# Earlier routing work around the last attention block: transposes and logits of the first three batches rescheduled, expert naming split from slot placement

A Trainium2 kernel in raw Bass, reviewed for correctness before it was run.

## The reference

~~~python
import numpy as np
import jax
import jax.numpy as jnp
def _softmax(x, axis=-1):
    return jax.nn.softmax(x, axis=axis)
def _gelu(x):
    return jax.nn.gelu(x, approximate=True)
def _silu(x):
    return jax.nn.silu(x)
def _sigmoid(x):
    return jax.nn.sigmoid(x)
def _layernorm(x, axis=-1, eps=1e-05):
    m = jnp.mean(x, axis=axis, keepdims=True)
    v = jnp.var(x, axis=axis, keepdims=True)
    return (x - m) / jnp.sqrt(v + eps)
def _scatter_add(tgt, idx, src, axis=0):
    return tgt.at[idx].add(src)
def _segment_sum(src, seg, n):
    return jax.ops.segment_sum(src, seg, n)
kernel_name = 'mk_audio_tower_d1_tok_audfeat768_r4_405c2b'
def setup_inputs(seed: int=0):
    np.random.seed(seed)
    _w = jnp.asarray
    def _rec_inputs():
        import jax
        import jax.numpy as jnp
        _rk = jax.random.key(seed)
        x = -0.000222058 + 0.999998 * jax.random.normal(jax.random.fold_in(_rk, 1), (4, 1024, 192), jnp.float32)
        return x
    x = _rec_inputs()
    def _L0_tok_setup():
        import jax, jax.numpy as jnp
        import numpy as np
        B, S, D, K = (8, 1024, 192, 7)
        EPS = 1e-05
        key = jax.random.key(seed)
        k0, k1, k2, k3, k4 = jax.random.split(key, 5)
        return {'x': jax.random.normal(k0, (B, S, D), jnp.float32), 'w_dw': jax.random.normal(k1, (D, 1, K), jnp.float32) * 0.2, 'b_dw': jax.random.normal(k2, (D,), jnp.float32) * 0.02, 'w_pw': jax.random.normal(k3, (D, D, 1), jnp.float32) * 0.03, 'b_pw': jax.random.normal(k4, (D,), jnp.float32) * 0.02, 'gamma': jnp.ones((D,), jnp.float32), 'beta': jnp.zeros((D,), jnp.float32)}
    _L0_tok_all = _L0_tok_setup()
    _L0_tok_in = {k: v for k, v in _L0_tok_all.items() if k in ('w_dw', 'b_dw', 'w_pw', 'b_pw', 'gamma', 'beta')}
    del _L0_tok_all
    def _L0_attn_setup():
        import math
        import jax, jax.numpy as jnp
        import numpy as np
        D_MODEL = 192
        NUM_HEADS = 12
        NUM_KV_HEADS = 12
        FEATURE_DIM = 16
        HEAD_DIM = D_MODEL // NUM_KV_HEADS
        EPS = 1e-12
        R2 = math.sqrt(2.0)
        RD = math.sqrt(FEATURE_DIM)
        RRD = math.sqrt(RD)
        def taylor_exp(x):
            b, h, l, f = x.shape
            x2 = (x[..., :, None] * x[..., None, :]).reshape(b, h, l, f * f) / R2
            ones = jnp.ones((b, h, l, 1), dtype=x.dtype)
            return jnp.concatenate([ones, x / RRD, x2 / RD], axis=-1)
        key = jax.random.key(seed)
        k0, k1, k2, k3, k4 = jax.random.split(key, 5)
        B, L = (1, 128)
        hidden_states = jax.random.normal(k0, (B, L, D_MODEL), dtype=jnp.float32)
        s = 0.02
        Wq = jax.random.normal(k1, (FEATURE_DIM * NUM_HEADS, D_MODEL), dtype=jnp.float32) * s
        Wk = jax.random.normal(k2, (FEATURE_DIM * NUM_KV_HEADS, D_MODEL), dtype=jnp.float32) * s
        Wv = jax.random.normal(k3, (NUM_KV_HEADS * HEAD_DIM, D_MODEL), dtype=jnp.float32) * s
        Wo = jax.random.normal(k4, (D_MODEL, NUM_HEADS * HEAD_DIM), dtype=jnp.float32) * s
        return {'hidden_states': hidden_states, 'Wq': Wq, 'Wk': Wk, 'Wv': Wv, 'Wo': Wo}
    _L0_attn_all = _L0_attn_setup()
    _L0_attn_in = {k: v for k, v in _L0_attn_all.items() if k in ('Wq', 'Wk', 'Wv', 'Wo')}
    del _L0_attn_all
    def _L0_ffn_setup():
        import jax, jax.numpy as jnp
        import numpy as np
        B, N, D, E = (2, 512, 192, 8)
        H = 4 * D
        TARGET_SPARSITY = 0.6
        K_KEEP = int(N * (1.0 - TARGET_SPARSITY))
        V_MAX, FEAT_CLAMP, ETA = (3.0, 10.0, 1.0)
        def _bk_gii(v):
            dr, di = (v, jnp.full_like(v, -ETA))
            def cf(reverse):
                init = (jnp.full((v.shape[0],), 1e+18, v.dtype), jnp.zeros((v.shape[0],), v.dtype))
                def step(c, d):
                    ar, ai = c
                    drr, dii = d
                    den = ar * ar + ai * ai
                    out = (drr - ar / den, dii + ai / den)
                    return (out, out)
                _, (r, i) = jax.lax.scan(step, init, (dr.T, di.T), reverse=reverse)
                return (r.T, i.T)
            ar, ai = cf(False)
            br, bi = cf(True)
            cr, ci = (ar + br - dr, ai + bi - di)
            den = cr * cr + ci * ci
            return (cr / den, -ci / den)
        key = jax.random.key(seed)
        ks = jax.random.split(key, 8)
        s = 0.02
        return {'x': jax.random.normal(ks[0], (B, N, D), jnp.float32), 'Wg': jax.random.normal(ks[1], (D, E), jnp.float32) * s, 'bg': jnp.zeros((E,), jnp.float32), 'W1': jax.random.normal(ks[2], (E, D, H), jnp.float32) * s, 'b1': jnp.zeros((E, H), jnp.float32), 'W2': jax.random.normal(ks[3], (E, H, D), jnp.float32) * s, 'b2': jnp.zeros((E, D), jnp.float32), 'Wv': jax.random.normal(ks[4], (D,), jnp.float32) * s, 'bv': jnp.zeros((), jnp.float32), 'Wm': jax.random.normal(ks[5], (D,), jnp.float32) * s, 'bm': jnp.zeros((), jnp.float32), 'Wo': jax.random.normal(ks[6], (2, D), jnp.float32) * s, 'bo': jnp.zeros((D,), jnp.float32), 'bk_scale': jnp.ones((), jnp.float32)}
    _L0_ffn_all = _L0_ffn_setup()
    _L0_ffn_in = {k: v for k, v in _L0_ffn_all.items() if k in ('Wg', 'bg', 'W1', 'b1', 'W2', 'b2', 'Wv', 'bv', 'Wm', 'bm', 'Wo', 'bo', 'bk_scale')}
    del _L0_ffn_all
    return {'x': x, 'L0_tok_w_dw': _L0_tok_in['w_dw'], 'L0_tok_b_dw': _L0_tok_in['b_dw'], 'L0_tok_w_pw': _L0_tok_in['w_pw'], 'L0_tok_b_pw': _L0_tok_in['b_pw'], 'L0_tok_gamma': _L0_tok_in['gamma'], 'L0_tok_beta': _L0_tok_in['beta'], 'L0_attn_Wq': _L0_attn_in['Wq'], 'L0_attn_Wk': _L0_attn_in['Wk'], 'L0_attn_Wv': _L0_attn_in['Wv'], 'L0_attn_Wo': _L0_attn_in['Wo'], 'L0_ffn_Wg': _L0_ffn_in['Wg'], 'L0_ffn_bg': _L0_ffn_in['bg'], 'L0_ffn_W1': _L0_ffn_in['W1'], 'L0_ffn_b1': _L0_ffn_in['b1'], 'L0_ffn_W2': _L0_ffn_in['W2'], 'L0_ffn_b2': _L0_ffn_in['b2'], 'L0_ffn_Wv': _L0_ffn_in['Wv'], 'L0_ffn_bv': _L0_ffn_in['bv'], 'L0_ffn_Wm': _L0_ffn_in['Wm'], 'L0_ffn_bm': _L0_ffn_in['bm'], 'L0_ffn_Wo': _L0_ffn_in['Wo'], 'L0_ffn_bo': _L0_ffn_in['bo'], 'L0_ffn_bk_scale': _L0_ffn_in['bk_scale']}
def reference(x, L0_tok_w_dw, L0_tok_b_dw, L0_tok_w_pw, L0_tok_b_pw, L0_tok_gamma, L0_tok_beta, L0_attn_Wq, L0_attn_Wk, L0_attn_Wv, L0_attn_Wo, L0_ffn_Wg, L0_ffn_bg, L0_ffn_W1, L0_ffn_b1, L0_ffn_W2, L0_ffn_b2, L0_ffn_Wv, L0_ffn_bv, L0_ffn_Wm, L0_ffn_bm, L0_ffn_Wo, L0_ffn_bo, L0_ffn_bk_scale):
    import jax
    import jax.numpy as jnp
    def _L0_tok_ref(x, w_dw, b_dw, w_pw, b_pw, gamma, beta):
        import jax, jax.numpy as jnp
        import numpy as np
        B, S, D, K = (8, 1024, 192, 7)
        EPS = 1e-05
        d = w_dw.shape[0]
        h = jnp.transpose(x, (0, 2, 1))
        h = jax.lax.conv_general_dilated(h, w_dw, window_strides=(1,), padding='SAME', dimension_numbers=('NCH', 'OIH', 'NCH'), feature_group_count=d) + b_dw[None, :, None]
        h = jnp.einsum('od,bds->bos', w_pw[:, :, 0], h) + b_pw[None, :, None]
        h = jax.nn.relu(h)
        h = jax.lax.reduce_window(h, -jnp.inf, jax.lax.max, (1, 1, 2), (1, 1, 2), 'VALID')
        h = jnp.transpose(h, (0, 2, 1))
        y = jnp.real(jnp.fft.fft2(h))
        mu = jnp.mean(y, axis=-1, keepdims=True)
        var = jnp.var(y, axis=-1, keepdims=True)
        return (y - mu) * jax.lax.rsqrt(var + EPS) * gamma + beta
    def _L0_attn_ref(hidden_states, Wq, Wk, Wv, Wo):
        import math
        import jax, jax.numpy as jnp
        import numpy as np
        D_MODEL = 192
        NUM_HEADS = 12
        NUM_KV_HEADS = 12
        FEATURE_DIM = 16
        HEAD_DIM = D_MODEL // NUM_KV_HEADS
        EPS = 1e-12
        R2 = math.sqrt(2.0)
        RD = math.sqrt(FEATURE_DIM)
        RRD = math.sqrt(RD)
        def taylor_exp(x):
            b, h, l, f = x.shape
            x2 = (x[..., :, None] * x[..., None, :]).reshape(b, h, l, f * f) / R2
            ones = jnp.ones((b, h, l, 1), dtype=x.dtype)
            return jnp.concatenate([ones, x / RRD, x2 / RD], axis=-1)
        b, l, _ = hidden_states.shape
        q = (hidden_states @ Wq.T).reshape(b, l, NUM_HEADS, FEATURE_DIM).transpose(0, 2, 1, 3)
        k = (hidden_states @ Wk.T).reshape(b, l, NUM_KV_HEADS, FEATURE_DIM).transpose(0, 2, 1, 3)
        v = (hidden_states @ Wv.T).reshape(b, l, NUM_KV_HEADS, HEAD_DIM).transpose(0, 2, 1, 3)
        q = taylor_exp(q)
        k = taylor_exp(k)
        kv = k[..., None, :] * v[..., :, None]
        kv = jnp.cumsum(kv, axis=2)
        num = jnp.einsum('bhlD,bhldD->bhld', q, kv)
        den = jnp.einsum('bhlD,bhlD->bhl', q, jnp.cumsum(k, axis=2)) + EPS
        y = num / den[..., None]
        y = y.transpose(0, 2, 1, 3).reshape(b, l, NUM_HEADS * HEAD_DIM)
        return y @ Wo.T
    def _L0_ffn_ref(x, Wg, bg, W1, b1, W2, b2, Wv, bv, Wm, bm, Wo, bo, bk_scale):
        import jax, jax.numpy as jnp
        import numpy as np
        B, N, D, E = (2, 512, 192, 8)
        H = 4 * D
        TARGET_SPARSITY = 0.6
        K_KEEP = int(N * (1.0 - TARGET_SPARSITY))
        V_MAX, FEAT_CLAMP, ETA = (3.0, 10.0, 1.0)
        def _bk_gii(v):
            dr, di = (v, jnp.full_like(v, -ETA))
            def cf(reverse):
                init = (jnp.full((v.shape[0],), 1e+18, v.dtype), jnp.zeros((v.shape[0],), v.dtype))
                def step(c, d):
                    ar, ai = c
                    drr, dii = d
                    den = ar * ar + ai * ai
                    out = (drr - ar / den, dii + ai / den)
                    return (out, out)
                _, (r, i) = jax.lax.scan(step, init, (dr.T, di.T), reverse=reverse)
                return (r.T, i.T)
            ar, ai = cf(False)
            br, bi = cf(True)
            cr, ci = (ar + br - dr, ai + bi - di)
            den = cr * cr + ci * ci
            return (cr / den, -ci / den)
        probs = jax.nn.softmax(x @ Wg + bg, axis=-1)
        top_p = jnp.max(probs, axis=-1)
        comb = jax.nn.one_hot(jnp.argmax(probs, -1), E, dtype=x.dtype) * top_p[..., None]
        h = jax.nn.gelu(jnp.einsum('bnd,edh->ebnh', x, W1) + b1[:, None, None, :])
        y = jnp.einsum('ebnh,ehd->ebnd', h, W2) + b2[:, None, None, :]
        ffn_out = jnp.einsum('ebnd,bne->bnd', y, comb)
        v = jnp.clip(ffn_out @ Wv + bv, -V_MAX, V_MAX)
        scores = jax.nn.sigmoid(x @ Wm + bm)
        thr = jax.lax.top_k(scores, K_KEEP)[0][:, -1]
        mask = (scores >= thr[:, None]).astype(x.dtype)
        gr, gi = _bk_gii(v)
        feats = jnp.clip(jnp.stack([gr, gi], -1) * mask[..., None], -FEAT_CLAMP, FEAT_CLAMP)
        return ffn_out + bk_scale * (feats @ Wo + bo)
    h = _L0_tok_ref(x, L0_tok_w_dw, L0_tok_b_dw, L0_tok_w_pw, L0_tok_b_pw, L0_tok_gamma, L0_tok_beta)
    h = h + _L0_attn_ref(_layernorm(h, axis=-1), L0_attn_Wq, L0_attn_Wk, L0_attn_Wv, L0_attn_Wo)
    h = h + _L0_ffn_ref(_layernorm(h, axis=-1), L0_ffn_Wg, L0_ffn_bg, L0_ffn_W1, L0_ffn_b1, L0_ffn_W2, L0_ffn_b2, L0_ffn_Wv, L0_ffn_bv, L0_ffn_Wm, L0_ffn_bm, L0_ffn_Wo, L0_ffn_bo, L0_ffn_bk_scale)
    return h
_drawn_inputs = setup_inputs
def setup_inputs(seed=0):
    import zlib
    import numpy as np
    out = dict(_drawn_inputs(seed))
    spreads = {'L0_tok_gamma': (1.0, 0.2),
     'L0_tok_beta': (0.0, 0.1),
     'L0_ffn_bg': (0.0, 0.601),
     'L0_ffn_b1': (0.0, 0.8),
     'L0_ffn_b2': (0.0, 0.445),
     'L0_ffn_bo': (0.0, 0.1)}
    factors = {'L0_attn_Wq': 8.0,
     'L0_attn_Wk': 8.0,
     'L0_attn_Wv': 5.44,
     'L0_attn_Wo': 5.75,
     'L0_ffn_W1': 3.888,
     'L0_ffn_W2': 3.597,
     'L0_ffn_Wv': 28.667,
     'L0_ffn_Wm': 8.0,
     'L0_ffn_Wo': 8.0}
    for name, (base, spread) in spreads.items():
        noise = np.random.default_rng([zlib.crc32(name.encode()), seed]).standard_normal(out[name].shape)
        drawn = base * np.exp(spread * noise) if base else spread * noise
        out[name] = jnp.asarray(drawn.astype(out[name].dtype))
    for name, factor in factors.items():
        out[name] = (out[name] * factor).astype(out[name].dtype)
    return out
~~~

## The kernel before

This version passed the check below.

Parts that the change does not touch are left out, as marked.

~~~python
from contextlib import ExitStack
import concourse.bass as bass
from concourse import mybir
P = 128
F32 = mybir.dt.float32
I32 = mybir.dt.int32
BF16 = mybir.dt.bfloat16
ALU = mybir.AluOpType
ACT = mybir.ActivationFunctionType
AX = mybir.AxisListType.X
B, S, D = 4, 1024, 192
DC = D // 2
DL = D - 128
TAPS = 7
HALO = TAPS // 2
N = S // 2
NT = N // P
TT = B * NT
NC = D // 2 + 1
NS = D // 2 - 1
NF = NT // 2
QT = N // 4
HEADS, HD = 12, 16
QUAD = 32
HG = HEADS // 4
HR = HD + 1
HC4 = 4 * HR
PAIR = 2
BLOCKS = (((0, 0),), ((1, 0),), ((2, 0), (3, N // 2)))
UNITS = [(g, blocks, pair) for g in range(HG) for blocks in BLOCKS for pair in range(2)]
NU = len(UNITS)
PER_GROUP = NU // HG
HEAD_OF = [0, 2, 4, 6, 1, 3, 5, 7, 8, 10, 9, 11]
TWICE = [8, 9, 10, 11, 9, 8, 11, 10]
Q_OF, K_OF = (0, 0, 1), (2, 4, 3)
KEY_BLOCKS = 3
# ... lines 37 to 42 left out
E, HID = 8, 768
HC = HID // P
UPS = HC // 2
SLOT_TILES = TT + E - 1
EARLY = TT - NT
SURE = -(-(EARLY * P - E * (P - 1)) // P)
PASSES = (slice(0, EARLY), slice(EARLY, TT))
KEEP = int(N * (1.0 - 0.6))
LCH = 32
CH = N // LCH
GR = 4
SL = LCH // GR
LEVELS = CH.bit_length() - 1
GROUP_SCALE = 2.0 ** -7
ROW = D + 4
ROUTE = slice(D + 1, D + 4)
EPS_LN = 1e-5
EPS_ATTN = 2e-12
V_MAX, CLAMP = 3.0, 10.0
MAGIC = float(0x5F3759DF)
RSQRT_ROUNDS = 3
class Steps:
# ... lines 65 to 70 left out
    def settle(self, but=0):
        self.eng.wait_ge(self.sem, self.count - but)
    def then(self, ins):
        self.mark(ins)
# ... lines 75 to 78 left out
def build(nc, t):
    with ExitStack() as ctx:
        def sb(name, shape, dt=F32):
            return ctx.enter_context(nc.sbuf_tensor(name, shape, dt))
        def sem(name):
            return ctx.enter_context(nc.semaphore(name))
        ring = [ctx.enter_context(nc.psum_tensor(f"ring{i}", [P, 2, 512], F32)) for i in range(2)]
        upper = ctx.enter_context(nc.psum_tensor("upper", [P, 4, 512], F32))
# ... lines 87 to 235 left out
        sums_of = [ring[0][:, 0, :], ring[0][:, 1, :], ring[1][:, 0, :], ring[1][:, 1, :],
                   att[0], att[1], att[2], misc]
        scan_tab = xn[:].rearrange("p t d -> p (t d)")[:, 0:LEVELS * P + LEVELS * 16 + B * CH + P]
        shift = [scan_tab[:, P * i:P * i + P] for i in range(LEVELS)]
# ... lines 240 to 242 left out
        def dram(name, shape, dt=F32):
            return nc.dram_tensor(name, shape, dt, kind="Internal").ap()
# ... lines 245 to 274 left out
        pre_copied = sem("prefix_copied")
        pt_done, pt_copied = sem("prefix_by_dim"), sem("prefix_by_dim_copied")
        s_done = sem("scores_done")
        sq_done = sem("squared")
# ... lines 279 to 281 left out
        tok_done = sem("attention_by_token")
        o_ready = sem("attention_normalised")
        back_done, back_copied = sem("attention_turned_back"), sem("attention_turned_back_copied")
        wo_done = sem("attention_projected")
        attn_added = sem("attention_added")
        x2_ready = sem("x2_ready")
        dve_step, pool_step, act_step = sem("dve_step"), sem("pool_step"), sem("act_step")
        ones_rows = sem("bias_rows_ready")
        t2_done, t2_copied = sem("x2_transposed"), sem("x2T_copied")
        lg_done = sem("logits_done")
        nd_ready, ex_ready, sc_ready = sem("logits_shifted"), sem("exp_ready"), sem("score_ready")
        oh_ready, cnt_done = sem("one_hot_ready"), sem("counts_done")
        pos_ready, te_ready = sem("positions_ready"), sem("tile_experts_ready")
        s_fill, s_scatter = sem("slots_filled"), [sem("first_tokens_scattered"), sem("last_tokens_scattered")]
        mask_ready, mt_done, mt_copied = sem("mask_ready"), sem("mask_transposed"), sem("mask_t_copied")
        s_mask = sem("mask_in_lanes")
        st_done, st_copied = sem("scores_transposed"), sem("score_t_copied")
        s_sc_out, s_sc_in = sem("scores_stored"), sem("scores_spread")
        s_w1a, s_w1b, s_w2 = sem("w1a_loaded"), sem("w1b_loaded"), sem("w2_loaded")
# ... lines 301 to 320 left out
        CONV = [(wdw, "w_dw"), (vec2, "vec2"), (ident, "ident")]
        FRONT = [(wpw, "w_pw"), (dft_c, "dft_c"), (cos_n, "cos_n"), (sin_n, "sin_n")]
        ATTN = [(gamma, "gamma"), (beta, "beta"), (wqk, "wqk"), (wv, "wv"),
                (wo, "wo"), (kmask, "kmask"), (tile_id, "tile_id"), (pref, "pref"), (steps, "steps"), (ones, "ones")]
        MOE = [(tri_strict, "tri_strict"), (rev, "rev"), (thr, "thr"), (tidx, "tidx"), (wgm, "wgm"),
               (wvrow, "wvrow"), (bvcol, "bvcol"), (onecol, "onecol"), (scale3, "scale3"), (token_row, "token_row"),
               (b1t, "b1t")]
        TILE_PAIRS = (SLOT_TILES - 1) // 2
        LAST_PAIR = TILE_PAIRS - 1
        assert SLOT_TILES % 2 == 1
        IN_DRAM = SLOT_TILES - 2
        assert SURE == 5 and SURE % 2 == 1
        WARM_START, WARM_CONV, WARM_FOLD = 26, 26, 20
        WARM_PROJECT, WARM_EXPERTS, WARM_FEATURES, WARM_ROWS = 56, 32, 14, 10
# ... lines 335 to 354 left out
        def _(sp):
            def load(dst, name, s):
                sp.dma_start(dst if isinstance(dst, bass.AP) else dst[:], t[name]).then_inc(s, 16)
            def load_x(b):
                if b > 0:
                    sp.wait_ge(tap_sums_done, min(b, 2))
                    sp.wait_ge(conv_done, 2 * b)
                sp.dma_start(xin[:, 0, HALO:HALO + S], t["x"][b, 0:P, :]).then_inc(s_x, 16)
# ... lines 363 to 423 left out
            sp.dma_start(wof, t["wof"]).then_inc(s_wof, 16)
            sp.wait_ge(lg_done, B)
            sp.dma_start(x2T[0:B * CH, 0, 0:2 * P + 4], t["row_tab"]).then_inc(s_rows, 16)
            sp.wait_ge(s_ys[0], 16 * TILE_PAIRS)
            sp.wait_ge(s_ys[1], 16 * (TILE_PAIRS - 1))
            sp.dma_start(v_raw[0:B * CH, :], v_lanes, allow_slow_non_contiguous=True).then_inc(s_lane, 16)
            sp.wait_ge(mt_copied, 1)
            sp.dma_start(mask_l[:], mask_t[:]).then_inc(s_mask, 16)
            sp.wait_ge(s_ys[0], 16 * (TILE_PAIRS + 1))
            sp.wait_ge(s_ys[1], 16 * TILE_PAIRS)
            sp.wait_ge(t2_done, B)
            for b in range(B):
                sp.dma_start(x2_all[:, NT * b:NT * b + NT, 0:D],
                             ffn_dram[N * b:N * b + N, 0:D].rearrange("(n p) d -> p n d", p=P)
                             ).then_inc(s_ffn[b], 16)
            store_out(sp, 0)
            sp.wait_ge(s_out, 16 * 2 * B)
        @block.gpsimd
        def _(pool):
            minus_one = pool.to_reg(-1.0)
# ... lines 444 to 466 left out
            for n, tiles in enumerate(PASSES):
                pool.wait_ge(x2_ready, (B - 1, B)[n])
                pool.wait_ge(pos_ready, n + 1)
                for i in range(tiles.start, tiles.stop):
                    nc.gpsimd.indirect_dma_start(xs_dram, bass.IndirectOffsetOnAxis(pos_i[:, i:i + 1], 0),
                                                 x2_all[:, i, :], None).then_inc(s_scatter[n], 16)
            def store_slots(i, slot):
                if i == IN_DRAM:
# ... lines 475 to 483 left out
        def _(act):
# ... lines 485 to 492 left out
                nc.scalar.activation(gh[:, :, 0:D], ring[0][:, :, 0:D], ACT.Copy).then_inc(gh_copied, 1)
                act.wait_ge(row_done, b + 1)
                if b > 0:
                    act.wait_ge(xn_ready, b)
                    act.wait_ge(xt_done, 2 * b)
                nc.scalar.activation(y[:, 0:2, 0:NC], ring4[1][:, 0:2, NS:D], ACT.Copy).then_inc(a_copied, 1)
                nc.scalar.activation(xn[:, 0:2, 0:NS], ring4[1][:, 0:2, 0:NS], ACT.Copy).then_inc(a_copied, 1)
            def attend(b):
                if b == B - 1:
                    for done in range(B - 1):
                        turned(done)
                if b == 0:
                    act.wait_ge(s_wa, 16 * len(ATTN))
                act.wait_ge(pt_done, b + 1)
                if b > 0:
                    act.wait_ge(ot_copied, HG * b)
                nc.scalar.activation(prefT[:].rearrange("p g t -> p (g t)"), misc[:, 480:480 + HG * NT], ACT.Copy
                                     ).then_inc(pt_copied, 1)
                for n in range(NU):
                    act.wait_ge(s_done, NU * b + n + 1)
                    if n == 0 and b > 0:
                        act.wait_ge(wo_done, b)
                    if n >= 4 or b > 0:
                        act.wait_ge(av_done, NU * b + n - 3)
                    nc.scalar.activation(squares(n), score_bank(b, n)[:, :, 0:unit_width(n)], ACT.Square,
                                         bias=ones[:, 0:1], scale=0.25).then_inc(sq_done, 1)
                    if b == B - 1 and n == 3:
                        exponents(0)
            def turned_back(b):
                act.wait_ge(back_done, 2 * b + 2)
                nc.scalar.activation(att_T, back_bank, ACT.Copy).then_inc(back_copied, 1)
            def project(b):
                if b == 0:
                    copy_taps(1)
                if b > 0:
                    act.wait_ge(v_done, b)
# ... lines 529 to 543 left out
                                     scale=kmask[:, 1:2]).then_inc(qk_copied, 1)
                act.wait_ge(v_done, b + 1)
                if b == 0:
                    act.wait_ge(zeroed, 2)
                else:
                    act.wait_ge(av_done, NU * b)
                nc.scalar.activation(va[:, :, :, 0:HD],
                                     ring4[1][:, :, 0:D].rearrange("p t (h d) -> p t h d", d=HD),
                                     ACT.Copy).then_inc(v_copied, 1)
                if b > 0:
                    turned_back(b - 1)
                act.wait_ge(pre_done, b + 1)
                nc.scalar.activation(pref[0:NT, :].rearrange("p (h d) -> p h d", d=QUAD)[:, :, 0:HR],
                                     misc[0:NT, 2 * P:2 * P + HG * HC4].rearrange("p (h d) -> p h d", d=HR), ACT.Copy
                                     ).then_inc(pre_copied, 1)
            for dst, name in CONV:
                act.dma_start(dst[:], t[name]).then_inc(s_wc, 16)
            act.wait_ge(s_wc, 16 * len(CONV))
            nc.scalar.activation(gh[:, 0, 0:TAPS], wdw[:, 0, :], ACT.Identity, bias=vec2[:, 0, 1:2]
                                 ).then_inc(act_step, 1)
            def copy_taps(n):
                act.wait_ge(tap_sums_done, n + 1)
                nc.scalar.activation(conv_s, att[n], ACT.Identity, bias=vec2[:, 0, 1:2]).then_inc(tap_sums_copied, 1)
            copy_taps(0)
            def exponents(n):
                act.wait_ge(nd_ready, n + 1)
                nc.scalar.activation(ex[:, PASSES[n], :], ex[:, PASSES[n], :], ACT.Exp).then_inc(ex_ready, 1)
            def turned(b):
                act.wait_ge(t2_done, b + 1)
                if b >= 2:
                    act.wait_ge(lg_done, b - 1)
                nc.scalar.activation((xnT, x2T)[b % 2][0:DC, :, :], turn_bank(b)[0:DC, :, :],
                                     ACT.Copy).then_inc(t2_copied, 1)
            order(front, project, attend)
            turned_back(B - 1)
            turned(B - 1)
            def copy_slots(i, slot):
                act.wait_ge(xst_done, i + 1)
                ahead(act, up_done, i - 1)
                nc.scalar.activation(xsT[slot][:], att[slot][:, 0:2 * P].rearrange("p (c n) -> p c n", c=2),
                                     ACT.Copy).then_inc(xst_copied, 1)
            def gelu(i, slot):
# ... lines 586 to 609 left out
        def _(dve):
# ... lines 611 to 651 left out
            def pool(b):
                V = nc.vector
# ... lines 654 to 671 left out
            def untangle(b):
# ... lines 673 to 682 left out
                st.then(nc.vector.tensor_tensor(y[:, :, 1:NC - 1], y[:, :, 1:NC - 1], sine, ALU.subtract))
            def sums(b, g):
                dve.wait_ge(pt_copied, b + 1)
                dve.wait_ge(av_done, NU * b + PER_GROUP * (g + 1))
                nc.vector.tensor_tensor(oT[:, g, :].rearrange("p (t n) -> p t n", n=P),
                                        att[g % 2].rearrange("p (t n) -> p t n", n=P),
                                        prefT[:, g, :, None].to_broadcast([P, NT, P]), ALU.add).then_inc(ot_copied, 1)
            def normalise(b):
# ... lines 691 to 700 left out
                if b > 0:
                    sums(b - 1, 0)
                layernorm(lambda i: h_all[:, NT * b + i, :], lambda i: xn[:, i, :])
                nc.vector.tensor_copy(nz[:, 0:1], xn[:, 0, 0:1]).then_inc(xn_ready, 1)
            def front(b):
# ... lines 706 to 715 left out
                else:
                    sums(b - 1, 1)
                    if b < B - 1:
                        convolve(b + 1)
                    sums(b - 1, 2)
            def project(b):
                if b > 0:
                    divide(b - 1)
                if b == B - 1:
                    add_attended(b - 1)
                    normalise_again(b - 1)
            def attend(b):
                if b == B - 1:
                    choose(0)
                    place(0)
                    for g in range(HG):
                        sums(b, g)
            def normalise_again(b):
                layernorm(lambda i: h_all[:, NT * b + i, :], lambda i: x2_all[:, NT * b + i, 0:D])
                nc.vector.tensor_copy(nz[:, 0:1], x2_all[:, NT * b, 0:1]).then_inc(x2_ready, 1)
            def divide(b):
                dve.wait_ge(tok_done, b + 1)
                st.then(nc.vector.reciprocal(rden[:].rearrange("p g t q -> p g (t q)"),
                                             by_token[:, :, :, :, HD].rearrange("p g t q -> p g (t q)")))
                for g in range(HG):
                    nc.vector.tensor_tensor(attended[:, g, :, :, :], by_token[:, g, :, :, 0:HD],
                                            rden[:, g, :, :, None].to_broadcast([P, NT, 4, HD]), ALU.mult
# ... lines 743 to 748 left out
            V = nc.vector
# ... lines 750 to 752 left out
            def choose(n):
                tiles = PASSES[n]
                shape = [P, tiles.stop - tiles.start, E]
                dve.wait_ge(s_wm, 16 * len(MOE))
                dve.wait_ge(lg_done, (B - 1, B)[n])
                dve.wait_ge(pt_copied, B)
                st.then(V.tensor_copy(lg[:, tiles, :], misc[:, 0:16 * TT].rearrange(
                    "p (t e) -> p t e", e=16)[:, tiles, 0:E + 1]))
# ... lines 761 to 769 left out
            def place(n):
# ... lines 771 to 814 left out
                st.then(V.tensor_tensor(beyond, beyond, wide_t(step), ALU.mult))
                st.then(V.tensor_tensor(found, found, beyond, ALU.add))
                st.then(V.tensor_tensor(found, found, oh[:, tiles, :], ALU.mult))
                st.then(V.tensor_reduce(pos[:, tiles], found, AX, ALU.add))
                st.then(V.tensor_copy(pos_i[:, tiles], pos[:, tiles]))
                dve.wait_ge(ex_ready, n + 1)
                st.mark(V.tensor_copy(x2_all[:, tiles, ROUTE], token_row[:, tiles, :]))
                st.then(V.tensor_reduce(mx[:, tiles], ex[:, tiles, :], AX, ALU.add))
                V.reciprocal(x2_all[:, tiles, D], mx[:, tiles]).then_inc(pos_ready, 1)
                te_all, te_known, over_f, over_8 = (te[:, k, :] for k in range(4))
                at_tile = lambda ap: ap[:, :, None].to_broadcast([1, SLOT_TILES + 1, E])
                passed = wide[0:1, 0:(SLOT_TILES + 1) * E].rearrange("p (t e) -> p t e", e=E)
                if n == 0:
                    st.then(V.scalar_tensor_tensor(base2, full, -float(P), tot, ALU.mult, ALU.add))
                    st.mark(V.tensor_copy(more, base2))
                    st.mark(V.tensor_scalar(room_end, frac_base, float(P), None, ALU.add))
                    st.then(V.tensor_tensor(base2, base2, frac_base, ALU.add))
                    st.then(V.tensor_tensor(passed, at_tile(tidx), ends[0:1, None, :].to_broadcast(
                        [1, SLOT_TILES + 1, E]), ALU.is_ge))
# ... lines 834 to 836 left out
                    st.then(V.tensor_scalar(over_8, tidx[:], eight[0:1, 0:1], None, ALU.subtract))
                    st.then(V.scalar_tensor_tensor(te_known, over_f, float(E), te_known, ALU.min, ALU.add))
                    st.then(V.scalar_tensor_tensor(te_known, passed[:, :, E - 1], -float(E), te_known, ALU.mult,
                                                   ALU.add))
                    st.then(V.tensor_scalar(te_all, over_8, 0.0, -float(E), ALU.is_ge, ALU.mult))
                    st.then(V.tensor_tensor(te_known, te_known, te_all, ALU.add))
                else:
# ... lines 844 to 846 left out
                    st.then(V.tensor_tensor(te_all, te_all, te_known, ALU.add))
                    V.tensor_scalar(te_i[:, SURE:], te_all[:, SURE:], float(E - 1), None, ALU.min).then_inc(te_ready, 1)
            st.then(nc.vector.memset(nz[:], 0.0))
            st.mark(nc.vector.memset(pooled[:, 0, N // 2:], 0.0))
# ... lines 851 to 855 left out
            nc.vector.memset(gh[:, 0, D:D + NC], 0.0).then_inc(gh_zeroed, 1)
            for m in (xnT, x2T):
                nc.vector.memset(m[DC:DC + 1, :, :], 1.0).then_inc(ones_rows, 1)
            dve.wait_ge(s_wc, 16 * len(CONV))
            st.settle()
            nc.vector.tensor_tensor(taps, ident[:, None, :].to_broadcast([P, TAPS, P]),
                                    wdw[:, 1, :, None].to_broadcast([P, TAPS, P]), ALU.mult
                                    ).then_inc(taps_ready, 1)
# ... lines 864 to 880 left out
            def copy_out(i, slot, pair):
# ... lines 882 to 884 left out
                out = ys[slot][:, 0:D]
                V.tensor_tensor(out, att[2][:, 0:D], b2[:, bass.ds(e * D, D)], ALU.add
                                ).then_inc(ys_copied, 1)
                dve.wait_ge(ys_copied, i + 1)
# ... lines 889 to 908 left out
            dve.wait_ge(s_w1a, 16)
            dve.wait_ge(s_done, NU * B)
            divide(B - 1)
            dve.wait_ge(s_w1b, 16)
            fetch_w1(0, 0)
            fetch_w1(1, 1)
            add_attended(B - 1)
            normalise_again(B - 1)
            choose(1)
            fetch_w1(2, 0)
            place(1)
            dve.wait_ge(s_meta[0], 16)
            dve.wait_ge(s_w2, 32)
            dve.wait_ge(te_ready, 2)
            for i in range(SLOT_TILES - 1):
                if i == SURE:
                    dve.wait_ge(s_meta[1], 16)
                    dve.wait_ge(s_sc_in, 16)
                copy_out(i, i % 2, i // 2)
                if i + 3 < SLOT_TILES:
                    fetch_w1(i + 3, (i + 3) % 2)
                if i >= SURE and i - SURE < TT:
                    count_higher(i - SURE)
                if i == 0:
# ... lines 933 to 948 left out
            half = B * CH
            lanes = att[1][:, 256:256 + LCH]
            st.mark(V.tensor_scalar(v2[0:half, :], lanes[0:half, :], bvcol[0:half, 0:1], -V_MAX, ALU.add, ALU.max))
            st.then(V.tensor_scalar(v2[half:P, :], lanes[half:P, ::-1], bvcol[half:P, 0:1], -V_MAX,
                                    ALU.add, ALU.max))
            by_group = v2[:].rearrange("p (g l) -> p g l", g=GR)
            st.mark(V.tensor_scalar(vv[:, :, :, 0], by_group, V_MAX, -1.0, ALU.min, ALU.mult))
            st.then(V.tensor_scalar(vv[:, :, :, 1], by_group, V_MAX, None, ALU.min))
            for l in range(SL):
                new, one, two = qq[:, l + 2, :, :, :], qq[:, l + 1, :, :, :], qq[:, l, :, :, :]
# ... lines 959 to 982 left out
            for i in range(LEVELS):
                dve.wait_ge(lm_ready, i + 1)
                dve.wait_ge(lm_shifted, i + 1)
                shifted = (att[0], misc)[i % 2][:, 16 * i:16 * i + 16].rearrange("p (k j) -> p k j", j=4)
                times(lm[(i + 1) % 2][:], lm[i % 2][:], shifted).then_inc(lm_ready, 1)
                dve.wait_ge(s_ffn[i], 16)
                hb = h_all[:, NT * i:NT * i + NT, :]
                st.mark(V.tensor_tensor(hb, hb, x2_all[:, NT * i:NT * i + NT, 0:D], ALU.add))
            dve.wait_ge(s_wof, 16)
            dve.wait_ge(s_rows, 16)
# ... lines 993 to 996 left out
            dve.wait_ge(start_done, 1)
            lane_start = att[0][:, 64:68]
            st.mark(V.tensor_copy(start[:, 0, :, :].rearrange("p s c -> p (s c)"), lane_start))
            st.then(V.tensor_tensor(gp[:, 0:GR - 1, :, :], gm[:, 0:GR - 1, :, :],
# ... lines 1001 to 1056 left out
        def _(pe):
            def keep_clock(n, bank=att[2]):
                for _ in range(n):
                    nc.tensor.matmul(bank[:, 0:2 * P], idle[:, 0:P], idle[:], start=True, stop=True)
# ... lines 1061 to 1111 left out
            def project(b):
# ... lines 1113 to 1127 left out
                            last = nc.tensor.matmul(out[:, h, 2 * P * i:2 * P * i + 2 * P],
                                                    wqk[rows_of(h), 1, 2 * r + i, :], xT_short[rows_of(h), :],
                                                    start=False, stop=(i == 1))
                    last.then_inc(qk_done, 1)
                pe.wait_ge(qk_copied, KEY_BLOCKS * b + 1)
                by_tile([ring4[1][:, i, 0:D] for i in range(NT)], xT, wv, v_done)
                if b > 0:
                    turn_attended(b - 1)
                    pe.wait_ge(qk_copied, KEY_BLOCKS * b + 3)
                    turn_back(b - 1)
                else:
                    keep_clock(8, misc)
                pe.wait_ge(v_copied, b + 1)
                for j in range(NT):
                    last = nc.tensor.matmul(misc[0:NT, 2 * P:2 * P + HG * HC4], steps[:, j, :],
                                            va[:, j, :, 0:HR], start=(j == 0), stop=(j == NT - 1))
                last.then_inc(pre_done, 1)
                if b == B - 1:
                    output(b - 1)
            def prefix_by_dim(b):
                pe.wait_ge(pre_copied, b + 1)
                for g in range(HG):
                    at = 480 + NT * g
                    last = nc.tensor.matmul(misc[:, at:at + NT], pref[0:NT + 1, P * g:P * g + P], tile_id[0:NT + 1, :],
                                            start=True, stop=True)
                last.then_inc(pt_done, 1)
            def turn_attended(b):
                pe.wait_ge(ot_copied, HG * (b + 1))
                for g in range(HG):
                    for i in range(NT):
                        last = nc.tensor.transpose(att[g][:, P * i:P * i + P], oT[:, g, P * i:P * i + P], ident[:])
                last.then_inc(tok_done, 1)
            def turned_chunks(out, rows, done):
                for i in range(NT):
                    last = nc.tensor.transpose(out[:, 0, P * i:P * i + P], rows[:, i, 0:P], ident[:])
                last.then_inc(done, 1)
                for i in (0, 2, 1, 3):
                    last = nc.tensor.matmul(out[rows_of(i // 2), 1, P * (i % 2):P * (i % 2) + P], rows[:, i, P:D],
                                            ident[:], start=True, stop=True)
                last.then_inc(done, 1)
            def by_tile(out, chunks, w, done):
                for i in range(NT):
                    nc.tensor.matmul(out[i], chunks[:, P * i:P * i + P], w[:, 0, :], start=(i % 2 == 0), stop=False)
                for i in (0, 2, 1, 3):
                    rows, at = rows_of(i // 2), N + P * (i % 2)
                    last = nc.tensor.matmul(out[i], chunks[rows, at:at + P], w[rows, 1, :],
                                            start=False, stop=(i % 2 == 1))
                last.then_inc(done, 1)
            def turn_back(b):
                pe.wait_ge(o_ready, HG * (b + 1))
                turned_chunks(ring[0], att_tok, back_done)
            def output(b):
                pe.wait_ge(back_copied, b + 1)
                by_tile([projected[:, i // 2, i % 2, :] for i in range(NT)], att_T, wo, wo_done)
            def attend(b):
# ... lines 1183 to 1185 left out
                def scores(n):
                    g, blocks, _ = UNITS[n]
                    bank = score_bank(b, n)
                    if n == 1 and b < B - 1:
                        pe.wait_ge(y_done, b + 2)
                        pe.wait_ge(a_copied, 2 * (b + 2))
                    if n == 2 and sets == 3:
                        pe.wait_ge(pt_copied, b + 1)
                    if n >= sets:
                        pe.wait_ge(sq_done, NU * b + n - sets + 1)
# ... lines 1196 to 1202 left out
                def values(n):
                    g, blocks, _ = UNITS[n]
                    if n == 0 and b > 0:
                        pe.wait_ge(attn_added, b)
                    if n == 2 * PER_GROUP:
                        pe.wait_ge(ot_copied, HG * b + 1)
                    pe.wait_ge(p_ready, NU * b + n + 2)
                    for j, at in blocks:
                        for u in (n, n + 1):
                            for i, h in enumerate(unit_heads(u)):
                                q = h % 4
                                last = nc.tensor.matmul(att[g % 2][QUAD * q:QUAD * q + QUAD, P * j:N],
                                                        va[:, j, h, :], squares(u)[:, i, at:at + N - P * j],
                                                        start=(j == 0), stop=(j == 3))
                    last.then_inc(av_done, 2)
                for n in range(0, NU + 2, 2):
                    if n < NU:
                        scores(n)
                        scores(n + 1)
                    if b == B - 1 and n == 4:
                        count(0)
                    if n == NU and b < B - 1:
                        pe.wait_ge(sq_done, NU * b + NU - 2)
                        pe.wait_ge(xn_ready, b + 2)
                        turned_chunks(ring[0], xn, xt_done)
                    if n > 0:
                        values(n - 2)
            def turn(b):
                pe.wait_ge(x2_ready, b + 1)
                if b >= 2:
                    pe.wait_ge(t2_copied, b - 1)
                for c in range(2):
                    for i in range(NT):
                        last = nc.tensor.transpose(turn_bank(b)[0:DC, c, P * i:P * i + P],
                                                   x2_all[:, NT * b + i, DC * c:DC * c + DC], ident[:])
                last.then_inc(t2_done, 1)
            def count(n):
                pe.wait_ge(oh_ready, n + 1)
                chosen = oh[:, PASSES[n], :].rearrange("p t e -> p (t e)")
                w = chosen.shape[1]
                nc.tensor.matmul(misc[:, 2 * P:2 * P + w], tri_strict[:], chosen, start=True, stop=True)
                nc.tensor.matmul(misc[:, 3 * P:3 * P + w], ones[:], chosen, start=True, stop=True).then_inc(cnt_done, 1)
            def logits(b):
                for i in range(NT):
                    at = 16 * (NT * b + i)
                    for c in range(2):
                        last = nc.tensor.matmul(misc[:, at:at + E + 1],
                                                (xnT, x2T)[b % 2][0:DC + c, c, P * i:P * i + P],
                                                wgm[0:DC + c, c, :], start=(c == 0), stop=(c == 1))
                last.then_inc(lg_done, 1)
            def sum_taps(b):
                for tap in range(TAPS):
                    last = nc.tensor.matmul(att[b], taps[:, tap, :], of_parity(xin[:, 1, tap:tap + S], 0),
                                            start=(tap == 0), stop=(tap == TAPS - 1))
                last.then_inc(tap_sums_done, 1)
# ... lines 1258 to 1279 left out
            project(1)
            for b in range(1, B):
                if b + 1 < B:
                    pointwise(b + 1)
                    output(b - 1)
                    transform(b + 1)
                if b + 1 == B:
                    pe.wait_ge(s_wm, 16 * len(MOE))
                    pe.wait_ge(ones_rows, 2)
                    turn(0)
                    turn(1)
                    for done in range(b):
                        if done == b - 1:
                            turn(done)
                        pe.wait_ge(t2_copied, done + 1)
                        logits(done)
                attend(b)
                if b + 1 < B:
                    project(b + 1)
            pe.wait_ge(sq_done, NU * B)
            keep_clock(8, ring[1][:, 0, :])
            turn_attended(B - 1)
            keep_clock(6, ring[1][:, 0, :])
            turn_back(B - 1)
            keep_clock(6, ring[1][:, 0, :])
            output(B - 1)
            keep_clock(30, ring[1][:, 0, :])
            turn(B - 1)
            def turn_slots(i, slot, loads):
                pe.wait_ge(s_xs[slot], 32 * loads)
                ahead(pe, xst_copied, i - 1)
                nc.tensor.transpose(att[slot][:, 0:P], xs[slot][:, 0:P], ident[:])
                nc.tensor.transpose(att[slot][:, P:2 * P], xs[slot][:, P:2 * P], ident[:]).then_inc(xst_done, 1)
            def up(i, slot):
                pe.wait_ge(w1_fetched, 3 * i + 2)
# ... lines 1315 to 1325 left out
            def down(i, slot):
                e = pe.value_load(te_i[0:1, bass.ds(i, 1)], min_val=0, max_val=E - 1)
                ahead(pe, ys_copied, i)
                for c in range(HC):
                    if c % 2 == 0:
                        pe.wait_ge(gelu_done, HC * i + c + 2)
                    last = nc.tensor.matmul(att[2][:, 0:D], hT[slot][:, c, :],
                                            w2[:, bass.ds((e * HC + c) * D, D)],
                                            start=(c == 0), stop=(c == HC - 1))
# ... lines 1335 to 1338 left out
                up(2 * i + 1, 1)
                turn_slots(2 * i + 2, 0, i + 2)
                down(2 * i, 0)
                up(2 * i + 2, 0)
                if not last:
                    turn_slots(2 * i + 3, 1, i + 2)
                down(2 * i + 1, 1)
            turn_slots(0, 0, 1)
            turn_slots(1, 1, 1)
            pe.wait_ge(t2_copied, B)
            logits(B - 1)
            up(0, 0)
            up(1, 1)
            count(1)
            turn_slots(2, 0, 2)
            down(0, 0)
            up(2, 0)
            turn_slots(3, 1, 2)
            down(1, 1)
            pe.wait_ge(sc_ready, 1)
            pe.wait_ge(pos_ready, 2)
            nc.tensor.transpose(misc[0:TT, 2 * P:3 * P], score[:], ident[:]).then_inc(st_done, 1)
            up(3, 1)
            turn_slots(4, 0, 3)
# ... lines 1363 to 1371 left out
            pe.wait_ge(mask_ready, 1)
            nc.tensor.transpose(misc[0:TT, 384:384 + P], mask[:], ident[:]).then_inc(mt_done, 1)
            pe.wait_ge(s_scan, 16)
            pe.wait_ge(s_lane, 16)
            nc.tensor.matmul(att[1][:, 256:256 + LCH], both_ways, v_raw[0:B * CH, :], start=True, stop=False)
            for i in range(2):
                pe.wait_ge(lane_ready, i + 1)
                last = nc.tensor.matmul(att[1][:, 256:256 + LCH], own_lane[i], own_value[i], start=False, stop=(i == 1))
            last.then_inc(lanes_turned, 1)
            pe.wait_ge(ys_copied, SLOT_TILES)
            for i in range(LEVELS):
                at = (att[0], misc)[i % 2][:, 16 * i:16 * i + 16]
                nc.tensor.matmul(at, ident[:], unit[i], start=True, stop=False)
                pe.wait_ge(lm_ready, i + 1)
                nc.tensor.matmul(at, shift[i], lm[i % 2][:].rearrange("p i j -> p (i j)"), start=False, stop=True
                                 ).then_inc(lm_shifted, 1)
            nc.tensor.matmul(att[0][:, 64:68], ident[:], unit[0][:, 0:16:4], start=True, stop=False)
            pe.wait_ge(lm_ready, LEVELS + 1)
            nc.tensor.matmul(att[0][:, 64:68], shift[0], lm[LEVELS % 2][:, :, 0], start=False, stop=True
                             ).then_inc(start_done, 1)
            keep_clock(WARM_FEATURES)
# ... lines 1393 to 1409 left out
def layouts(inp, np):
    a = {k: np.asarray(v) for k, v in inp.items()}
    def chunked(w):
        return np.ascontiguousarray(w.reshape(2, DC, -1).transpose(1, 0, 2))
    o = {}
    def long_short(w):
# ... lines 1416 to 1488 left out
def kernel(**inputs):
# ... lines 1490 to 1494 left out
    for name, a in layouts(inputs, np).items():
        arrays[f"in_{name}"] = a
        t[name] = nc.dram_tensor(f"in_{name}", a.shape, mybir.dt.from_np(a.dtype), kind="ExternalInput").ap()
    t["out"] = nc.dram_tensor("out_0", (B * N, D), F32, kind="ExternalOutput").ap()
# ... lines 1499 to 1502 left out
~~~

## The change

The change shortens the last attention block's wait for three transposes and three sets of router logits. Batch 0 is transposed inside the last `project`, batch 1 just before the last `attend`. Batch 2 goes one half at a time through the spare bank `att[2]` inside the attention loop, with the vector engine copying it into `xnT`. Tile naming is split out of `place` into `name_tiles`, so that slot positions are published and scattered sooner, and the exponentials, counts and group sums move to fit.

~~~diff
--- before.py
+++ after.py
@@ -287,8 +287,9 @@
         x2_ready = sem("x2_ready")
         dve_step, pool_step, act_step = sem("dve_step"), sem("pool_step"), sem("act_step")
         ones_rows = sem("bias_rows_ready")
         t2_done, t2_copied = sem("x2_transposed"), sem("x2T_copied")
+        third_done, third_copied = sem("third_x2_transposed"), sem("third_x2T_copied")
         lg_done = sem("logits_done")
         nd_ready, ex_ready, sc_ready = sem("logits_shifted"), sem("exp_ready"), sem("score_ready")
         oh_ready, cnt_done = sem("one_hot_ready"), sem("counts_done")
         pos_ready, te_ready = sem("positions_ready"), sem("tile_experts_ready")
@@ -430,9 +431,10 @@
             sp.wait_ge(mt_copied, 1)
             sp.dma_start(mask_l[:], mask_t[:]).then_inc(s_mask, 16)
             sp.wait_ge(s_ys[0], 16 * (TILE_PAIRS + 1))
             sp.wait_ge(s_ys[1], 16 * TILE_PAIRS)
-            sp.wait_ge(t2_done, B)
+            sp.wait_ge(t2_done, B - 1)
+            sp.wait_ge(third_done, 2)
             for b in range(B):
                 sp.dma_start(x2_all[:, NT * b:NT * b + NT, 0:D],
                              ffn_dram[N * b:N * b + N, 0:D].rearrange("(n p) d -> p n d", p=P)
                              ).then_inc(s_ffn[b], 16)
@@ -498,10 +500,9 @@
                 nc.scalar.activation(y[:, 0:2, 0:NC], ring4[1][:, 0:2, NS:D], ACT.Copy).then_inc(a_copied, 1)
                 nc.scalar.activation(xn[:, 0:2, 0:NS], ring4[1][:, 0:2, 0:NS], ACT.Copy).then_inc(a_copied, 1)
             def attend(b):
                 if b == B - 1:
-                    for done in range(B - 1):
-                        turned(done)
+                    turned(1)
                 if b == 0:
                     act.wait_ge(s_wa, 16 * len(ATTN))
                 act.wait_ge(pt_done, b + 1)
                 if b > 0:
@@ -515,9 +516,9 @@
                     if n >= 4 or b > 0:
                         act.wait_ge(av_done, NU * b + n - 3)
                     nc.scalar.activation(squares(n), score_bank(b, n)[:, :, 0:unit_width(n)], ACT.Square,
                                          bias=ones[:, 0:1], scale=0.25).then_inc(sq_done, 1)
-                    if b == B - 1 and n == 3:
+                    if b == B - 1 and n == 11:
                         exponents(0)
             def turned_back(b):
                 act.wait_ge(back_done, 2 * b + 2)
                 nc.scalar.activation(att_T, back_bank, ACT.Copy).then_inc(back_copied, 1)
@@ -549,8 +550,10 @@
                     act.wait_ge(av_done, NU * b)
                 nc.scalar.activation(va[:, :, :, 0:HD],
                                      ring4[1][:, :, 0:D].rearrange("p t (h d) -> p t h d", d=HD),
                                      ACT.Copy).then_inc(v_copied, 1)
+                if b == B - 1:
+                    turned(0)
                 if b > 0:
                     turned_back(b - 1)
                 act.wait_ge(pre_done, b + 1)
                 nc.scalar.activation(pref[0:NT, :].rearrange("p (h d) -> p h d", d=QUAD)[:, :, 0:HR],
@@ -568,9 +571,9 @@
             def exponents(n):
                 act.wait_ge(nd_ready, n + 1)
                 nc.scalar.activation(ex[:, PASSES[n], :], ex[:, PASSES[n], :], ACT.Exp).then_inc(ex_ready, 1)
             def turned(b):
-                act.wait_ge(t2_done, b + 1)
+                act.wait_ge(t2_done, min(b, 2) + 1)
                 if b >= 2:
                     act.wait_ge(lg_done, b - 1)
                 nc.scalar.activation((xnT, x2T)[b % 2][0:DC, :, :], turn_bank(b)[0:DC, :, :],
                                      ACT.Copy).then_inc(t2_copied, 1)
@@ -725,12 +728,18 @@
                     add_attended(b - 1)
                     normalise_again(b - 1)
             def attend(b):
                 if b == B - 1:
+                    dve.wait_ge(lg_done, 1)
+                    for c in range(2):
+                        dve.wait_ge(third_done, c + 1)
+                        V.tensor_copy(xnT[0:DC, c, :], att[2][0:DC, :]).then_inc(third_copied, 1)
                     choose(0)
+                    sums(b, 0)
                     place(0)
-                    for g in range(HG):
-                        sums(b, g)
+                    name_tiles(0)
+                    sums(b, 1)
+                    sums(b, 2)
             def normalise_again(b):
                 layernorm(lambda i: h_all[:, NT * b + i, :], lambda i: x2_all[:, NT * b + i, 0:D])
                 nc.vector.tensor_copy(nz[:, 0:1], x2_all[:, NT * b, 0:1]).then_inc(x2_ready, 1)
             def divide(b):
@@ -820,8 +829,9 @@
                 dve.wait_ge(ex_ready, n + 1)
                 st.mark(V.tensor_copy(x2_all[:, tiles, ROUTE], token_row[:, tiles, :]))
                 st.then(V.tensor_reduce(mx[:, tiles], ex[:, tiles, :], AX, ALU.add))
                 V.reciprocal(x2_all[:, tiles, D], mx[:, tiles]).then_inc(pos_ready, 1)
+            def name_tiles(n):
                 te_all, te_known, over_f, over_8 = (te[:, k, :] for k in range(4))
                 at_tile = lambda ap: ap[:, :, None].to_broadcast([1, SLOT_TILES + 1, E])
                 passed = wide[0:1, 0:(SLOT_TILES + 1) * E].rearrange("p (t e) -> p t e", e=E)
                 if n == 0:
@@ -914,10 +924,11 @@
             fetch_w1(1, 1)
             add_attended(B - 1)
             normalise_again(B - 1)
             choose(1)
+            place(1)
             fetch_w1(2, 0)
-            place(1)
+            name_tiles(1)
             dve.wait_ge(s_meta[0], 16)
             dve.wait_ge(s_w2, 32)
             dve.wait_ge(te_ready, 2)
             for i in range(SLOT_TILES - 1):
@@ -1133,8 +1144,11 @@
                 by_tile([ring4[1][:, i, 0:D] for i in range(NT)], xT, wv, v_done)
                 if b > 0:
                     turn_attended(b - 1)
                     pe.wait_ge(qk_copied, KEY_BLOCKS * b + 3)
+                    if b == B - 1:
+                        turn(0)
+                        pe.wait_ge(t2_copied, 1)
                     turn_back(b - 1)
                 else:
                     keep_clock(8, misc)
                 pe.wait_ge(v_copied, b + 1)
@@ -1218,9 +1232,15 @@
                 for n in range(0, NU + 2, 2):
                     if n < NU:
                         scores(n)
                         scores(n + 1)
-                    if b == B - 1 and n == 4:
+                    if b == B - 1 and n in (2, 4):
+                        turn_third(n // 2 - 1)
+                    if b == B - 1 and n == 6:
+                        pe.wait_ge(third_copied, 2)
+                        pe.wait_ge(pt_copied, B)
+                        logits(2)
+                    if b == B - 1 and n == 8:
                         count(0)
                     if n == NU and b < B - 1:
                         pe.wait_ge(sq_done, NU * b + NU - 2)
                         pe.wait_ge(xn_ready, b + 2)
@@ -1228,15 +1248,23 @@
                     if n > 0:
                         values(n - 2)
             def turn(b):
                 pe.wait_ge(x2_ready, b + 1)
-                if b >= 2:
-                    pe.wait_ge(t2_copied, b - 1)
+                if b == B - 1:
+                    pe.wait_ge(t2_copied, 2)
                 for c in range(2):
                     for i in range(NT):
                         last = nc.tensor.transpose(turn_bank(b)[0:DC, c, P * i:P * i + P],
                                                    x2_all[:, NT * b + i, DC * c:DC * c + DC], ident[:])
                 last.then_inc(t2_done, 1)
+            def turn_third(c):
+                pe.wait_ge(x2_ready, 3)
+                if c > 0:
+                    pe.wait_ge(third_copied, c)
+                for i in range(NT):
+                    last = nc.tensor.transpose(att[2][0:DC, P * i:P * i + P],
+                                               x2_all[:, NT * 2 + i, DC * c:DC * c + DC], ident[:])
+                last.then_inc(third_done, 1)
             def count(n):
                 pe.wait_ge(oh_ready, n + 1)
                 chosen = oh[:, PASSES[n], :].rearrange("p t e -> p (t e)")
                 w = chosen.shape[1]
@@ -1285,15 +1313,12 @@
                     transform(b + 1)
                 if b + 1 == B:
                     pe.wait_ge(s_wm, 16 * len(MOE))
                     pe.wait_ge(ones_rows, 2)
-                    turn(0)
                     turn(1)
-                    for done in range(b):
-                        if done == b - 1:
-                            turn(done)
-                        pe.wait_ge(t2_copied, done + 1)
-                        logits(done)
+                    logits(0)
+                    pe.wait_ge(t2_copied, 2)
+                    logits(1)
                 attend(b)
                 if b + 1 < B:
                     project(b + 1)
             pe.wait_ge(sq_done, NU * B)
@@ -1344,13 +1369,13 @@
                     turn_slots(2 * i + 3, 1, i + 2)
                 down(2 * i + 1, 1)
             turn_slots(0, 0, 1)
             turn_slots(1, 1, 1)
-            pe.wait_ge(t2_copied, B)
+            pe.wait_ge(t2_copied, B - 1)
             logits(B - 1)
             up(0, 0)
+            count(1)
             up(1, 1)
-            count(1)
             turn_slots(2, 0, 2)
             down(0, 0)
             up(2, 0)
             turn_slots(3, 1, 2)
~~~

## The check

The check is the build for the chip, then a run in the instruction-level simulator with its race detector on. The run must end, and the outputs must be finite and agree with the reference within bounds. The ways it can end:

A. it passes
B. a data race: two accesses to the same memory (SBUF, PSUM or DRAM) that nothing orders, a PSUM bank conflict among them
C. a semaphore race: a wait that different increments can meet, or an increment or clear that is not ordered with a wait and can change what the wait sees
D. deadlock or hang: instructions wait on each other for ever, whether the build finds the cycle, the simulator stops, or the run times out
E. NaN or inf turns up in an output or on the way
F. wrong values: finite, but they differ from the reference by more than the check allows
G. a read of memory that was never written or still holds another tile's data, or an access out of bounds
H. the build refuses the kernel: no space, an operand or instruction that the hardware rules do not allow, or a check of the builder such as low-precision accumulation
I. the chip stops the program with an error

## The review, before the run

Numbers used: B=4, NU=18, PER_GROUP=6, HG=3, EARLY=12.

**Semaphore totals.** `t2_done` and `t2_copied` now end at 3, from batches 0, 1 and 3. `turned(3)` waits for `min(3, 2) + 1 = 3`, PE waits for `t2_copied` at `B - 1`, and SP waits for `t2_done` 3 plus `third_done` 2. `lg_done` still reaches 4. `third_done` and `third_copied` have one writer each and reach 2. All agree.

**xnT.** ACT writes batch 0 and PE waits `t2_copied, 1` before `logits(0)`. DVE waits `lg_done, 1` before overwriting, and `logits(2)` waits `third_copied, 2`. Row DC is not touched. Safe.

**att[2].** The last reader before the new use is `divide(2)`, ahead of `x2_ready` 3, which `turn_third` awaits. The second half waits `third_copied, 1`. `values` uses only `att[g % 2]`. Scores cannot occupy the `att[2]`/`misc` pair in the last attend, because `misc` holds logits there. Safe.

**ring[0] and ring[1].** `turn(0)` follows `qk_copied` 12, and `turn_back(2)` follows `t2_copied` 1. `turn(1)` follows `v_copied` 4, and `scores(1)` follows `t2_copied` 2. `turn(3)` follows all the squares. Safe.

**Deadlock in the last attend.**
- `logits(2)` at n=6 needs two DVE copies, which precede `choose(0)`.
- `sums(3, 0)` needs `av_done` 60, given by `values(4)` right after `logits(2)`.
- `count(0)` at n=8 needs only `choose(0)`.
- `exponents(0)` follows square 11, which needs `av_done` 62, reached by `values(6)` at n=8.
- `values(12)` needs `ot_copied` 10, given before `place(0)`.

No cycle. `count(1)` before `up(1, 1)` depends only on `choose(1)`. `place(1)` before `fetch_w1(2, 0)` is safe provided the unseen ACT order runs `exponents(1)` before the gelu of tile 2.

**Function split.** `name_tiles` uses `tot`, `full`, `base2` and `frac_base`. Their binding is not shown; if they were local to `place`, the build would stop. `base2` persists across passes, so views bound outside are likelier.

**misc, the place to trust least.** ACT in `project(3)` now runs: v copy, `turned(0)`, `turned_back(2)`, wait `pre_done`, then the copy out of `misc[0:NT, 2 * P:2 * P + HG * HC4]` with `pre_copied`.

PE waits `t2_copied, 1` in the middle of `project(3)`. It then issues the prefix matmuls, `output(2)` (which waits `back_copied` 3), `turn(1)` and `logits(0)`. The last writes `misc[:, 0:57]` on all partitions.

Each wait PE passes before `logits(0)` is met before the ACT prefix copy: `t2_copied` 1, `v_copied` 4 and `back_copied` 3 all precede it on ACT. `s_wm`, `ones_rows` and `x2_ready` say nothing about it. `pre_copied` is awaited only in `prefix_by_dim`; the whole tail of `project` is visible without it, and `attend(3)` comes after `logits(0)`.

In the old version `turned(0)` stood in ACT's `attend(3)`, after the prefix copy, so `t2_copied` 1 carried this ordering. Moving `turned(0)` ahead of the copy removed it.

The columns are disjoint (0:57 against 256:460), but bank and quadrant 0 are shared, and `start=True` acts on that whole bank. The Trainium skill's PSUM page says a TensorE write and a ScalarE read of one bank and quadrant collide even at disjoint columns, and asks for semaphore guards per bank rather than per address.

The code elsewhere orders such pairs: `choose` waits `pt_copied, B` only for the bank, the new `logits(2)` does the same, and the level loop alternates `att[0]` with `misc`. `logits(1)` is covered, since `t2_copied` 2 now comes after the prefix copy.

By the clock the two probably do not overlap. The copy takes about 0.3 µs from `back_copied`, while PE first runs eight projections and eight transposes. A detector that needs true overlap or shared bytes would stay silent; one that needs ordering per bank would report it.

**Numerics.** Same transposes and operands; no change.

Chances: A 37, B 49, C 1, D 5, E 0.5, F 1.5, G 1, H 4.5, I 0.5.

Forecast: B.

## The result

The version failed with a data race.

~~~text
PsumBankConflict: PSUM bank conflict (core 0): PE WRITE(upper) and the earlier Activation READ(upper) both use PSUM bank 7, partitions 0-31, and nothing orders them: the earlier instruction is Activation instruction #111 and engine PE is only synchronized with Activation instructions through #110. Two engines may not access one 2048-byte PSUM bank within the same 32-partition quadrant at the same time, reads included and whether or not their bytes overlap (here partitions 0-3 on Activation and 0-127 on PE): the bank is one single-ported RAM per partition and the hardware does not arbitrate. On trn2 the NEFF runs to completion and NRT reports TRAINIUM_NC_ERROR_TYPE_PSUM_COLLISION (NRT_EXEC_COMPLETED_WITH_ERR, code 1004), a colliding read can return corrupted data and a colliding Activation or DVE write is mostly dropped; measured for every pairing of a PE write, an Activation read or write and a DVE read or write in one block, clean across quadrants and across banks. Order the two with a semaphore wait, or put them on different banks. (neuron-cc's scheduler fences such pairs, in a pass concourse does not run; Tile serializes the accesses to each PSUM bank.)
Prior Instruction I-816 : ACT Activation wait:S[prefix_done]>=4 out=[dt.float32@pref_set:[[384, 4], [32, 12], [1, 17]]] in=[dt.float32@upper_set+1792:[[2048, 4], [1, 204]], 0, 1, 0] func=ActivationFunctionType.Copy  update:S[prefix_copied]++1
Current Instruction I-4500 :  PE Matmult out=[dt.float32@upper_set+1536:[[2048, 128], [1, 9]]] in=[dt.float32@wgm_set:[[18, 96], [1, 9]], dt.float32@xnT_set:[[1024, 96], [1, 128]]] start_tensor_calc=True stop_tensor_calc=False tile_size=(128, 128) tile_position=(0, 0) 
~~~

## The repair

A later version passed the same check. Against the failing version:

~~~diff
--- before.py
+++ after.py
@@ -1309,18 +1309,19 @@
             for b in range(1, B):
                 if b + 1 < B:
                     pointwise(b + 1)
                     output(b - 1)
                     transform(b + 1)
                 if b + 1 == B:
                     pe.wait_ge(s_wm, 16 * len(MOE))
                     pe.wait_ge(ones_rows, 2)
                     turn(1)
+                    pe.wait_ge(pre_copied, B)
                     logits(0)
                     pe.wait_ge(t2_copied, 2)
                     logits(1)
                 attend(b)
                 if b + 1 < B:
                     project(b + 1)
             pe.wait_ge(sq_done, NU * B)
             keep_clock(8, ring[1][:, 0, :])
             turn_attended(B - 1)
~~~

## Why

**What collides.** The tool names an Activation read and a PE write in PSUM bank 7. The read is `in=[dt.float32@upper_set+1792:[[2048, 4], [1, 204]]`: four partitions and 204 columns. That is `misc[0:NT, 2 * P:2 * P + HG * HC4]`, since NT is 4 and HG * HC4 is 3 × 68 = 204. With `2 * P` = 256, `misc` starts at offset 1792 − 256 = 1536 of `upper`. Its wait is `S[prefix_done]>=4`, so it is the prefix copy of `project(3)`.

The write is `[dt.float32@upper_set+1536:[[2048, 128], [1, 9]]]`: column 0 of `misc`, nine columns wide, with weights from `xnT` and `start_tensor_calc=True`. In `logits(b)` the column is `at = 16 * (NT * b + i)`, which is 0 only for b = 0 and i = 0. It is therefore the first matmul of `logits(0)`. Columns 0 to 8 and 256 to 459 do not meet, but they share the bank and partitions 0-3.

**How the order was lost.** Before the change, ACT called `turned(0)` in `attend(3)`, after the prefix copy of `project(3)`. PE waited for `t2_copied` 1 before `logits(0)`. That wait was about `xnT`, yet it also proved the prefix copy finished.

After the change ACT runs, in `project(3)`: the copy into `va`, `turned(0)`, `turned_back(2)`, `act.wait_ge(pre_done, b + 1)`, then the prefix copy with `pre_copied`. PE passes `t2_copied` 1 and `v_copied` 4 in `project(3)`, and `back_copied` 3 in `output(2)`. All three are raised before the prefix copy. PE then does `turn(1)` and `logits(0)`.

Nothing there waits for `pre_copied`; its only visible wait on PE is in `prefix_by_dim`. The tool's counts fit: the read is instruction #111 and PE is known to be past #110 only. The copy just before it in ACT's program is that of `turned_back(2)`, whose `back_copied` PE awaited.

`logits(1)` was not exposed. It waits for `t2_copied` 2, and `turned(1)` stands in ACT's `attend(3)`, after the prefix copy.

**The repair.** The only added line is `pe.wait_ge(pre_copied, B)` before `logits(0)`. `pre_copied` rises once per `project`, so 4 means that the copy of `project(3)` is done. This is a true ordering of the read before the write, not a way round the checker. It adds no cycle: the copy needs `pre_done` 4 and `back_done` 6, both of which PE raises inside `project(3)`, before it reaches the new wait.

The rest of the change stayed as it was and passed, so these parts were not at fault: the half-by-half transposes in `att[2]`, the DVE copies into `xnT`, the split of `name_tiles`, the moved `exponents(0)`, `count` calls and `sums`.

Merely moving `turned(0)` back behind the prefix copy would not do. In `project(3)` PE comes to `pe.wait_ge(t2_copied, 1)` first and raises `back_done` 6 and `pre_done` 4 only later. ACT would wait for both of these first, for `back_done` in `turned_back(2)`, and raise `t2_copied` only later, so each would wait for the other. Not run.

**Not settled.** The message says that nothing orders the two; it does not say that they overlapped in time.

## On a chip

It would do harm if the two accesses met in time: the Trainium skill's PSUM page reports that a TensorE write and a ScalarE read in one bank and quadrant raise `PSUM_COLLISION` with status 1004 even at disjoint columns, and that the read mostly returns wrong data, which here would go into `pref` and the attention sums. Nothing shown says whether they would meet: PE has eight projection matmuls and eight transposes to issue between the `back_copied` wait and `logits(0)`, so a run might stay clean by timing alone.

## The review in hindsight

The review was right in letter and place. The deciding step was to list every wait PE passes before `logits(0)` and to ask where each is raised in ACT's program: "Each wait PE passes before `logits(0)` is met before the ACT prefix copy". The second step was to see what the old position of `turned(0)` had provided: "so `t2_copied` 1 carried this ordering".

It judged by bank and quadrant rather than by bytes, and rightly cleared `logits(1)`. Its suspicion of the bindings in `name_tiles` was left open for want of the lines, and the repaired version, which keeps the split, closes it.

Its one soft spot is the weight of 37 on a pass, drawn from a timing estimate and doubt over the detector's rule. The code already showed the stricter rule at work: the new `logits(2)` waits for `pt_copied` before it writes `misc`, though the columns it writes lie apart from those ACT reads.

## What to carry to other kernels

When a signalling instruction moves earlier in its engine's program, list every instruction it has now overtaken and ask which of them other engines knew to be finished only through that signal. A wait named for one buffer may also be the only guard of another. For PSUM, do this by bank and 32-partition quadrant, with reads counted too: disjoint columns of one bank and quadrant still need a semaphore between two engines. Here the cure was a wait on the overtaken instruction's own semaphore, put before the first conflicting access; check that such a wait closes no cycle.
